# A change to a kernel

A Trainium2 kernel in raw Bass. Each change is traced through the code before it is run; then its result is given, and at the end why.

## The inputs

From the reference program:

~~~python
kernel_name = 'mk_pixart_resid_d1_seqx_r8_bc4d80'
~~~

The reference program's inputs, by name, type and shape:

~~~text
x: float32 [16, 128, 128]
ctx_1024: float32 [16, 128, 128]
cond_1024: float32 [16, 128]
L0_xcond_fusion_W: float32 [128, 256]
L0_xcond_fusion_b: float32 [128]
L0_xcond_ln_gamma: float32 [128]
L0_xcond_ln_beta: float32 [128]
L0_ffn_Wq: float32 [128, 128]
L0_ffn_bq: float32 [128]
L0_ffn_Wk: float32 [128, 128]
L0_ffn_bk: float32 [128]
L0_ffn_Wv: float32 [128, 128]
L0_ffn_bv: float32 [128]
L0_ffn_Wo: float32 [128, 128]
L0_ffn_bo: float32 [128]
L0_ffn_router_w: float32 [128, 1]
L0_ffn_router_b: float32 [1]
L0_ffn_W1: float32 [4, 128, 512]
L0_ffn_b1: float32 [4, 512]
L0_ffn_W2: float32 [4, 512, 128]
L0_ffn_b2: float32 [4, 128]
L0_ffn_ln1_g: float32 [128]
L0_ffn_ln1_b: float32 [128]
L0_ffn_ln2_g: float32 [128]
L0_ffn_ln2_b: float32 [128]
~~~

## The kernel

This version passes the check below. Parts that the changes do not touch are left out, as marked.

~~~python
from contextlib import ExitStack
import concourse.bass as bass
from concourse import mybir
F32 = mybir.dt.float32
BF16 = mybir.dt.bfloat16
F32R = mybir.dt.float32r
I32 = mybir.dt.int32
U32 = mybir.dt.uint32
ALU = mybir.AluOpType
ACT = mybir.ActivationFunctionType
AX = mybir.AxisListType
P = 128
# ... lines 13 to 15 left out
NHEAD = 16
HD = P // NHEAD
# ... lines 18 to 24 left out
VW = 32
R_COND, R_GAMMA, R_BETA, R_FB, R_BQ, R_BK, R_G1, R_B1LN, R_BV, R_B1 = 0, 4, 5, 6, 7, 8, 9, 10, 11, 12
NVEC = R_B1 + NE * FC
STEPS = 8
# ... lines 29 to 31 left out
PAIRS = STEPS // 2
def build(nc, x, ctx_w, cond, fusion_w, fusion_b, ln_gamma, ln_beta, wq, bq, wk, bk, wv, bv, wo, bo,
          router_w, router_b, w1, b1, w2, b2, ln1_g, ln1_b, ln2_g, ln2_b, out):
    B, S, D = x.shape
# ... lines 36 to 38 left out
    SCALE = float(HD) ** -0.5
    with ExitStack() as stack:
        def sb(name, shape, dt=F32):
            return stack.enter_context(nc.sbuf_tensor(name, shape, dt))
# ... lines 43 to 48 left out
        ident = sb("ident", [P, P])
        rw_s = sb("rw_s", [P, 1])
        ident_bf = sb("ident_bf", [P, P], BF16)
        row32 = sb("row32", [P, 32])
        pick = sb("pick", [P, 4, P], BF16)
        sel = sb("sel", [P, 4, NHEAD // 4, P], F32R)
# ... lines 55 to 67 left out
        with nc.sbuf_tensor("early", [P, 4, 4 * CHUNK], F32) as early:
            pass
        second_stacks = sb("second_stacks", [P, 2, NHEAD // 4, CHUNK], F32R)
        late = sb("late", [P, 2 * 4 * CHUNK])
        s_buf = early[:, 0, :].rearrange("p (i c) -> p i c", i=4)
# ... lines 73 to 90 left out
        q_st, k_st = ([sb(n, [P, NHEAD // 4, CHUNK], F32R), second_stacks[:, i, :, :]]
                      for i, n in enumerate(("q_st", "k_st")))
        v_z = sb("v_z", [P, TPC * NHEAD * VW + 3 * (VW + HD)])
        ones_z = sb("ones_z", [P, 4, VW])
        bv_cols = sb("bv_cols", [P, P])
        def v_block(t, hh):
            at = (t * NHEAD + hh) * VW
            return v_z[:, at:at + VW]
        def v_dims(j):
            at = j * (VW + HD)
            return v_z[:, at:at + TPC * 4 * 4 * VW].rearrange("p (n y) -> p n y", y=4 * VW)[:, :, 0:HD]
        mneg = sb("mneg", [P, 2, 4, 32], BF16)
        mnegT = sb("mnegT", [P, 2, P], BF16)
        probs = sb("probs", [P, 2, NHEAD, P])
# ... lines 105 to 129 left out
        before = sb("before", [P, NT + 1, NE])
# ... lines 131 to 133 left out
        used = sb("used", [1, NE], I32)
        have, left, taken = sb("have", [1, NE]), sb("left", [1, NE]), sb("taken", [1, NE])
        cut, fresh = sb("cut", [1, len(PHASES) - 1, NE + 1]), sb("fresh", [1, NE])
        jump = sb("jump", [1, NE - 1])
        past, shift = sb("past", [1, MOST, NE - 1]), sb("shift", [1, MOST, NE - 1])
        expert, moved = sb("expert", [1, MOST]), sb("moved", [1, MOST])
        steer = sb("steer", [1, 3, NS], I32)
        IN_LATE = 15
        rows_a = late[:, 0:IN_LATE * ROW].rearrange("p (i c) -> p i c", c=ROW)
        rows_b = x_rows[:, :, :].rearrange("p t c -> p (t c)")[:, 0:(NS - IN_LATE) * ROW].rearrange("p (i c) -> p i c", c=ROW)
        def sorted_tile(i):
            return rows_b[:, i - IN_LATE, :] if i >= IN_LATE else rows_a[:, i, :]
        b1_bc = a_both[:, :, :, :, :].rearrange("p d i t c -> p (d i t c)")
        b2_bc = ctx_rows[:, :, :].rearrange("p l c -> p (l c)")
        space = h[0]
        hid = space[:, 0:1024].rearrange("p (i c) -> p i c", i=2)
        hidT = space[:, 1024:2048].rearrange("p (i c) -> p i c", i=2)
        space = h[1]
        xs = space[:, 0:512].rearrange("p (i c) -> p i c", i=4)
        acc = space[:, 512:1024].rearrange("p (i c) -> p i c", i=4)
        acc_st = space[:, 1024:1048].rearrange("p (i c) -> p i c", i=4)
# ... lines 155 to 161 stand in the diff
        sc_p mx_r mT_p mT_s st_p exp_r pv_p att_r bv_c bvo_p bo_r wo_p r1_r xh1_r xh1T_p xaT_s key_p mask_r
        blank_r blanked consts cum_r rank_p place_r scattered0 scattered1 scattered2 scattered3 steer_r
        xsT_p xs_r hid_p hid_r hidT_p relu_r y_p acc_r acc_p acc_rs_r o_r dve2""".split()
        s = {n: sem(n) for n in names}
        x_in = [s[f"x_in{i}"] for i in range(NG)]
        tile_in = [sem(f"tile_in{i}") for i in range(NS)]
        scattered = [s[f"scattered{g}"] for g in range(NG)]
        def col(r):
            return vec[:, r:r + 1]
        def tiles(ap):
            return ap.rearrange("p (t c) -> p t c", c=P)
        def chunk_of(k):
            c = (k % STEPS) // 2
            return slice(c * CHUNK, (c + 1) * CHUNK)
        class Chain:
            def __init__(self, eng, sm, base=0):
                self.eng, self.sm, self.base, self.n = eng, sm, base, 0
            def mark(self, ins):
                ins.then_inc(self.sm, 1)
                self.n += 1
            def then(self, ins):
# ... lines 183 to 194 left out
        class Coefficients:
# ... lines 196 to 212 left out
            def link(self, i):
# ... lines 214 to 222 left out
                if i == 1:
                    return dve.scalar_tensor_tensor(out=w, in0=mdif, scalar=0.25, in1=mdif,
                                                    op0=ALU.mult, op1=ALU.mult)
                if i == 2:
                    return dve.scalar_tensor_tensor(out=v, in0=m2, scalar=1.0 / P, in1=w,
                                                    op0=ALU.mult, op1=ALU.add)
                if i == 3:
                    return dve.tensor_scalar(w.bitcast(U32), v.bitcast(U32), 1, None, ALU.logical_shift_right)
                if i == 4:
                    return dve.tensor_scalar(y.bitcast(I32), w.bitcast(I32), -1.0, RSQRT_MAGIC,
                                             ALU.mult, ALU.add)
                if i < 11:
                    step, j = divmod(i - 5, 3)
                    half, one_and_half = RSQRT_STEPS[step]
                    if j == 0:
                        return dve.scalar_tensor_tensor(out=w, in0=y, scalar=-half, in1=y,
                                                        op0=ALU.mult, op1=ALU.mult)
                    if j == 1:
                        return dve.tensor_tensor(w, w, v, ALU.mult)
                    return dve.scalar_tensor_tensor(out=self.rstd if step else y, in0=w, scalar=one_and_half,
                                                    in1=y, op0=ALU.add, op1=ALU.mult)
                return dve.scalar_tensor_tensor(out=self.nmr, in0=msum, scalar=-0.5, in1=self.rstd,
                                                op0=ALU.mult, op1=ALU.mult)
        def normalise(dve, dst, src, slot, first=0, between=None):
            for i in range(TPC):
                last = dve.tensor_scalar(dst(i), src(i), co[:, slot, 0, first + i:first + i + 1],
                                         co[:, slot, 1, first + i:first + i + 1], ALU.mult, ALU.add)
# ... lines 250 to 264 left out
        def _(sp):
            xr = x.rearrange("b s d -> s b d")
            r = 0
            for v in (cond[0:LAYERS, :], ln_gamma, ln_beta, fusion_b, bq, bk, ln1_g, ln1_b, bv,
                      b1.rearrange("e (c d) -> (e c) d", d=P)):
                v2 = v if len(v.shape) == 2 else v.rearrange("(o d) -> o d", o=1)
# ... lines 271 to 273 left out
                sp.dma_start(vec_rows[r:r + v2.shape[0], :], v2).then_inc(s["vec_in"], 16)
                r += v2.shape[0]
# ... lines 276 to 280 left out
            for t, v in ((bo_bc, bo), (g2_bc, ln2_g), (b2ln_bc, ln2_b), (rb_bc, router_b)):
                sp.dma_start(t[:, :], v.rearrange("(o d) -> o d", o=1).to_broadcast([P, v.shape[0]])).then_inc(s["bc_in"], 16)
# ... lines 283 to 288 left out
            sp.dma_start(table.ap().rearrange("(k p) c -> p k c", p=P),
                         blank[:, :].unsqueeze(1).to_broadcast([P, ROWS // P, ROW])).then_inc(s["blanked"], 16)
            sp.wait_ge(s["prep_T"], 1)
            sp.dma_start(b2_bc, b2.rearrange("(o e) d -> o (e d)", o=1).to_broadcast([P, NE * P])).then_inc(s["b12_in"], 16)
            sp.wait_ge(s["s_ready"], LAYERS * STEPS)
            sp.dma_start(b1_bc, b1.rearrange("(o e) f -> o (e f)", o=1).to_broadcast([P, NE * DFF])).then_inc(s["b12_in"], 16)
            for i in range(NS):
                b = phase_of(i)
                if i == first_slot[b]:
                    sp.wait_ge(s["steer_r"], b + 1)
                    for g in range(PHASES[b - 1][0] + 1 if b else 0, PHASES[b][0] + 1):
                        sp.wait_ge(scattered[g], 16 * TPC)
                row = sp.value_load(steer[0:1, 2, i:i + 1], min_val=0, max_val=ROWS - P)
                sp.dma_start(sorted_tile(i), table.ap()[bass.ds(row, P), :]).then_inc(tile_in[i], 16)
            sp.wait_ge(s["out_done"], 16 * NS)
        @block.gpsimd
        def _(pool):
            pool.memset(ident[:, :], 0.0).then_inc(s["ident_done"], 1)
            pool.memset(ident_bf[:, :], 0.0).then_inc(s["ident_done"], 1)
            pool.wait_ge(s["ident_done"], 2)
            for m in (ident[:, :], ident_bf[:, :]):
# ... lines 310 to 325 stand in the diff
                wait(pool, "s_ready", n - 2)
                for d in ((k % 2,) if dirs == 1 else (0, 1)):
                    keep = slice(1, P) if d == 0 else slice(0, P - 1)
                    pool.tensor_scalar(a_buf[d][:, (k // 2) % 2, :, keep], tiles(keep_buf[:, i, :])[:, :, keep],
                                       CLAMP_HI, CLAMP_LO, ALU.min, ALU.max).then_inc(s["decay"], 1)
            LN_LINKS = 8
            def layer_norm(l, j):
                m = l * PAIRS + j
                def after(i):
                    pool.wait_ge(s["ln_p"], LN_LINKS * m + i)
                slot = j % PAIRS
                mean_e, mean_o = pair_st[:, slot, :, 1], pair_st[:, slot, :, 4]
                diff, v, var4, r = (ln_tmp[:, i, :] for i in range(4))
                wait(pool, "st_r", m + 1)
                pool.tensor_tensor(diff, mean_e, mean_o, ALU.subtract).then_inc(s["ln_p"], 1)
                pool.tensor_tensor(ln_sum[:, :, :], pair_st[:, slot, :, 1:3], pair_st[:, slot, :, 4:6],
                                   ALU.add).then_inc(s["ln_p"], 1)
                after(1)
                pool.tensor_tensor(var4, diff, diff, ALU.mult).then_inc(s["ln_p"], 1)
                after(2)
                pool.tensor_scalar(v, ln_sum[:, :, 1], 4.0 / P, 4.0 * EPS, ALU.mult, ALU.add).then_inc(s["ln_p"], 1)
                after(4)
                pool.tensor_tensor(v, v, var4, ALU.add).then_inc(s["ln_p"], 1)
                after(5)
                pool.tensor_tensor(r, v, minus_half[:, :], ALU.pow).then_inc(s["ln_p"], 1)
                after(6)
                if m >= PAIRS:
                    for k in (2 * j, 2 * j + 1):
                        wait(pool, *norm_done(l - 1, k))
                pool.tensor_scalar(pair_co[:, slot, 0, :], r, -2.0, 1.0, ALU.mult, ALU.mult).then_inc(s["ln_p"], 1)
                pool.tensor_tensor(pair_co[:, slot, 1, :], ln_sum[:, :, 0], r, ALU.mult).then_inc(s["ln_p"], 1)
                after(8)
                pool.sem_inc(s["coef"], 1)
            for j in range(PAIRS):
                decay(0, 2 * j, dirs=2)
                if j >= 1:
                    layer_norm(0, j - 1)
            for l in range(1, LAYERS):
                for j in range(PAIRS):
                    decay(l, 2 * j)
# ... lines 366 to 372 stand in the diff
            pool.wait_ge(s["consts"], 1)
            pool.affine_select(out=low_tri[:, :], in_=ones_f[:, :], compare_op=ALU.is_gt, fill=0.0, base=0,
                               pattern=[[1, P]], channel_multiplier=-1).then_inc(s["consts"], 1)
            for e in range(NE):
                pool.memset(which[:, :, e:e + 1], float(e)).then_inc(s["consts"], 1)
                pool.memset(before[:, 0, e:e + 1], float(REGION * e // P)).then_inc(s["consts"], 1)
            pool.iota(pay[:, :, 2 * P:ROW].bitcast(I32), pattern=[[P, NT], [0, ROW - 2 * P]], base=0,
                      channel_multiplier=1).then_inc(s["consts"], 1)
            for b in range(len(PHASES)):
                pool.iota(room[0:1, b, :], pattern=[[-REGION, NE]], base=P - 1 if b == len(PHASES) - 1 else 0,
                          channel_multiplier=0).then_inc(s["consts"], 1)
            pool.iota(row0[0:1, :], pattern=[[P, MOST]], base=0, channel_multiplier=0).then_inc(s["consts"], 1)
            pool.iota(per_slot[0:1, :, :], pattern=[[P, MOST], [0, NE - 1]], base=0,
                      channel_multiplier=0).then_inc(s["consts"], 1)
            for b in range(len(PHASES) - 1):
                pool.memset(cut[:, b, 0:1], 0.0).then_inc(s["consts"], 1)
                pool.memset(cut[:, b, NE:NE + 1], float(P * PHASES[b][1])).then_inc(s["consts"], 1)
            LINKS = 8
            def coefficients(n, slot):
                def after(i):
                    pool.wait_ge(s["norm_p"], LINKS * n + i)
# ... lines 394 to 399 left out
                pool.tensor_tensor(var4, diff, diff, ALU.mult).then_inc(s["norm_p"], 1)
                after(2)
                pool.tensor_scalar(v, norm_sum[:, :, 1], 4.0 / P, 4.0 * EPS, ALU.mult, ALU.add).then_inc(s["norm_p"], 1)
# ... lines 403 to 407 left out
                pool.tensor_scalar(norm_co[:, slot, 0, :], r, 2.0, 1.0, ALU.mult, ALU.mult).then_inc(s["norm_p"], 1)
                pool.tensor_tensor(norm_co[:, slot, 1, :], norm_sum[:, :, 0], r, ALU.mult).then_inc(s["norm_p"], 1)
                after(8)
                pool.sem_inc(s["norm_co_r"], 1)
            def residual(g):
                pool.wait_ge(s["xn_r"], g + 1)
                wait(pool, "r1_r", g - 1)
                pool.tensor_tensor(xnb[:, g % 2, :, :], xn[:, :, :], bo_bc[:, :].unsqueeze(1).to_broadcast([P, TPC, P]),
                                   ALU.add).then_inc(s["xnb_r"], 1)
            def skip_rows(g):
                pool.wait_ge(s["x1_r"], g + 1)
                pool.tensor_tensor(pay[:, TPC * g:TPC * g + TPC, P:2 * P], x1[:, :, :],
                                   b2ln_bc[:, :].unsqueeze(1).to_broadcast([P, TPC, P]), ALU.add).then_inc(s["x1b_r"], 1)
# ... lines 421 to 454 left out
            def spread(p):
                pool.wait_ge(s["acc_r"], min(2 * p + 2, NS))
                wait(pool, "acc_rs_r", p)
                pool.tensor_scalar(acc_var[:, :], acc_mv[:, p % 4, :, 1], EPS, 1.0, ALU.add, ALU.mult).then_inc(s["acc_p"], 1)
# ... lines 459 to 479 left out
        def _(pe):
            def turn(dst, src, n=P):
                return pe.transpose(dst, src, ident[0:n, 0:n])
            pe.wait_ge(s["ident_done"], 4)
# ... lines 484 to 486 left out
            last.then_inc(s["prep_T"], 1)
            pe.wait_ge(s["vec_in"], 16 * 10)
            turn(bank[1][:, 0:NVEC], vec_rows[:, :], NVEC).then_inc(s["prep_T"], 1)
            def turn_x(c):
                pe.wait_ge(s["x_norm"], c + 1)
                for t in range(TPC):
                    last = turn(rows_bank(c)[:, t * P:(t + 1) * P], n_buf[:, c, t, :])
                last.then_inc(s["x_rowsT"], 1)
            def gate_in(l, k, layer0=False):
                n = l * STEPS + k
                if layer0:
                    wait(pe, "b_r", n - 2)
                    pe.wait_ge(s["x_cols"], k // 2 + 1)
                    pe.matmul(u_bank(k, True)[:, :], gate_wT[:, 0, 0:P], xT[:, chunk_of(k)],
                              start=True, stop=True).then_inc(s["u_ready"], 2)
                    return
                wait(pe, "b_r", n - 1)
                wait(pe, "h_ready", n - STEPS + 1)
                pe.matmul(u_bank(k, False)[:, :], gate_wT[:, l, 0:P], h[k % 2][:, chunk_of(k)],
                          start=True, stop=True).then_inc(s["u_ready"], 1)
            def to_rows(l, k):
                n, m = l * STEPS + k, l * PAIRS + k // 2
                if l == 0 and 0 <= k < 4:
                    pe.wait_ge(s["x_cols"], k + 1)
                wait(pe, "s_ready", n + 1)
                if m >= 2:
                    wait(pe, *norm_done(l, k - 4))
# ... lines 514 to 521 stand in the diff
            def to_cols(l, k):
                n = l * STEPS + k
                wait(pe, *norm_done(l, k))
                wait(pe, "h_ready", n)
                for t in range(TPC):
                    last = turn(cols_bank[:, t * P:(t + 1) * P], n_buf[:, k % 4, t, :])
# ... lines 528 to 534 stand in the diff
                    to_rows(l, 2 * j - 2)
                if first <= j - 3 < last:
                    to_cols(l, 2 * j - 6)
                if not layer0:
                    gate_in(l, 2 * j + 1)
                if first <= j - 1 < last:
                    to_rows(l, 2 * j - 1)
                if first <= j - 3 < last:
                    to_cols(l, 2 * j - 5)
            for j in range(PAIRS):
                window(0, j, layer0=True)
                for c in ((1, 2), (3,), (), ())[j]:
                    turn_x(c)
                if j == 1:
                    pe.wait_ge(s["fw_in"], 16)
                    for a in range(2):
                        last = turn(bank[6][:, a * P:(a + 1) * P], fw_rows[:, a, :])
                    last.then_inc(s["prep_T"], 1)
                    pe.wait_ge(s["prep_cols"], 3)
            for l in range(1, LAYERS):
                for j in range(PAIRS):
                    window(l, j, first=-PAIRS)
            def fusion(g, dst=bank[6]):
                if g:
                    pe.wait_ge(s["qs_act"], 4 * g)
                    pe.wait_ge(s["h_ready"], LAYERS * STEPS)
                    pe.wait_ge(s["s_ready"], LAYERS * STEPS)
                pe.matmul(dst[:, :], fwT[:, 0, :], h[0][:, g * CHUNK:(g + 1) * CHUNK], start=True, stop=False)
                pe.matmul(dst[:, :], fwT[:, 1, :], h[1][:, g * CHUNK:(g + 1) * CHUNK], start=False,
                          stop=True).then_inc(s["fus_p"], 1)
            def turn_fusion(g, dst=bank[7]):
                pe.wait_ge(s["fus_s"], g + 1)
                for t in range(TPC):
                    last = turn(dst[:, t * P:(t + 1) * P], fus[:, t * P:(t + 1) * P])
                last.then_inc(s["fusT_p"], 1)
            def turn_xn(g, dst=bank[7]):
                pe.wait_ge(s["xn_r"], g + 1)
                for t in range(TPC):
                    last = turn(dst[:, t * P:(t + 1) * P], xn[:, t, :])
                last.then_inc(s["xnT_p"], 1)
            def keys(g, dst=bank[7]):
                pe.wait_ge(s["xnT_s"], g + 1)
                pe.matmul(dst[:, :], wk_s[:, :], xnT[:, :], start=True, stop=True).then_inc(s["k_p"], 1)
            def queries(g, dst=bank[6]):
                wait(pe, "v_r", g)
                pe.matmul(dst[:, :], wq_s[:, :], xnT[:, :], start=True, stop=True).then_inc(s["q_p"], 1)
            def stack_bank(g, j):
                return bank[j] if g == 0 else bank[7 - j % 2]
            def stack_keys(g):
                for j in range(4):
# ... lines 585 to 590 left out
                    for lo, src in enumerate((k_hi, k_lo)):
                        last = pe.matmul(stack_bank(g, j)[:, :], sel[:, lo, j, :], src[:, :], start=(lo == 0), stop=(lo == 1))
                    last.then_inc(s["ks_p"], 1)
            def stack_queries(g):
                for j in range(4):
# ... lines 596 to 601 left out
                    for lo, src in enumerate((q_hi, q_lo)):
                        last = pe.matmul(stack_bank(g, j)[:, :], sel[:, 2 + lo, j, :], src[:, :], start=(lo == 0), stop=(lo == 1))
                    last.then_inc(s["qs_p"], 1)
            def values(g, dst=bank[6]):
                pe.wait_ge(s["fus_s"], min(g + 2, NG))
                for t in range(TPC):
                    last = pe.matmul(dst[:, t * P:(t + 1) * P], xnT[:, t * P:(t + 1) * P], wv_s[:, :],
                                     start=True, stop=True)
                last.then_inc(s["v_p"], 1)
            def head_rows(h, i, t):
                at = 32 * (2 * i + h)
                return slice(at, at + 32), slice(t * P, (t + 1) * P)
# ... lines 614 to 622 left out
            def score_step(n, h):
# ... lines 624 to 632 left out
                for j in range(4):
# ... lines 634 to 641 left out
                    for i in range(2):
                        rows, at = head_rows(1 - h, i, t)
                        last = pe.matmul(exp_banks[:, i, j, :], pick[rows, j, :], mnegT[rows, n % 2, :],
# ... lines 645 to 697 left out
            to_rows(LAYERS - 1, STEPS - 2)
            pe.wait_ge(s["h_ready"], (LAYERS - 1) * STEPS + 2)
            pe.wait_ge(s["b_r"], LAYERS * STEPS)
            fusion(0, bank[0])
            to_cols(LAYERS - 1, STEPS - 6)
            to_rows(LAYERS - 1, STEPS - 1)
            to_cols(LAYERS - 1, STEPS - 5)
            turn_fusion(0, bank[1])
            to_cols(LAYERS - 1, STEPS - 4)
            to_cols(LAYERS - 1, STEPS - 3)
            turn_xn(0, bank[0])
            pe.wait_ge(s["attw_in"], 64)
            keys(0, bank[1])
            queries(0, bank[0])
            to_cols(LAYERS - 1, STEPS - 2)
            to_cols(LAYERS - 1, STEPS - 1)
            pe.wait_ge(s["mask_done"], 3)
            stack_keys(0)
            stack_queries(0)
            pe.wait_ge(s["bv_c"], 1)
            pe.matmul(bank[4][:, 0:P], bv_cols[:, :], wo_s[:, :], start=True, stop=True).then_inc(s["bvo_p"], 1)
            fusion(1)
            for half in range(HALVES):
# ... lines 721 to 727 stand in the diff
                if t == 1 and g < NG - 1:
                    keys(g + 1)
                if t == 2 and 1 <= g < NG - 1:
                    back_to_cols(g - 1)
                if t == 3 and g < NG - 2:
                    fusion(g + 2)
                if n >= 1:
                    weighted_values(n - 1)
                if t == 2 and g == NG - 1:
                    router(g - 1)
                score_step(n, 1)
                if t == 0:
                    values(g)
                if t == 1 and g < NG - 1:
                    queries(g + 1)
                if t == 2 and 1 <= g < NG - 1:
                    router(g - 1)
                if t == 2 and g < NG - 1:
                    stack_queries(g + 1)
                if t == 3 and g < NG - 2:
# ... lines 748 to 781 left out
            def output(i):
                at = chosen.pop(i)
                dst = bank[(7, 4)[i % 2]][:, 0:P]
# ... lines 785 to 788 left out
                pe.matmul(dst, xs[:, i % 4, :], ident[:, :], is_transpose=True, start=True, stop=False)
                pe.wait_ge(s["relu_r"], i + 1)
                for c in range(FC):
                    last = pe.matmul(dst, hidT[:, i % 2, c * P:(c + 1) * P], w2_s[:, bass.ds(at + c * P, P)],
# ... lines 793 to 795 left out
            weighted_values(NT - 1)
            for i in range(-1, NS + 1):
                if i + 2 < NS:
                    turn_tile(i + 2)
                if i + 1 in first_slot[:-1]:
                    pe.wait_ge(s["steer_r"], phase_of(i + 1) + 1)
                if 0 <= i + 1 < NS:
                    hidden(i + 1)
                if i == 2:
                    back_to_cols(NG - 1)
                if i == 3:
                    router(NG - 1)
                if 0 <= i < NS:
                    turn_hidden(i)
                if 0 <= i - 1 < NS:
                    output(i - 1)
                if i == -1:
                    project(NG - 1)
                if i == 4:
                    ranks(NG - 1)
        @block.scalar
# ... lines 817 to 822 stand in the diff
            act.activation(vec[:, :], bank[1][:, 0:NVEC], ACT.Identity)
            act.activation(neg_gamma[:, :], bank[1][:, R_GAMMA:R_GAMMA + 1], ACT.Identity, scale=-1.0)
            act.activation(neg_beta[:, :], bank[1][:, R_BETA:R_BETA + 1], ACT.Identity, scale=-1.0)
            act.activation(gate_wT[:, :, P + 1], bank[1][:, R_COND:R_COND + LAYERS], ACT.Identity, scale=-1.0)
            act.activation(gate_wT[:, :, P], bank[1][:, R_COND:R_COND + LAYERS], ACT.Identity).then_inc(s["prep_cols"], 1)
            act.wait_ge(s["prep_cols"], 2)
            def x_cols(c):
                act.wait_ge(s["x_rowsT"], c + 1)
                act.activation(xT[:, c * CHUNK:(c + 1) * CHUNK], rows_bank(c)[:, :], ACT.Identity).then_inc(s["x_cols"], 1)
            def gates(l, k, layer0=False):
                n, i = l * STEPS + k, k % 4
                dirs = 2 if layer0 else 1
                wait(act, "u_ready", n + dirs)
                wait(act, "decay", n - 2)
                src = u_bank(k, layer0)[:, :]
                w = gate_wT[:, l]
                sign = 1.0 if layer0 else -1.0
                act.activation(keep_buf[:, i, :], src, ACT.Sigmoid, bias=w[:, P + 1:P + 2],
                               scale=-sign).then_inc(s["keep_r"], dirs)
                act.activation(src, src, ACT.Tanh, bias=w[:, P:P + 1], scale=sign).then_inc(s["gated"], dirs)
            def norm(l, k):
                wait(act, "coef", l * PAIRS + k // 2 + 1)
                wait(act, "cols_ready", l * STEPS + k - 3)
                slot, at = (k // 2) % PAIRS, TPC * (k % 2)
                for i in range(TPC):
                    last = act.activation(n_buf[:, k % 4, i, :], rows_bank(k)[:, i * P:(i + 1) * P], ACT.Identity,
                                          scale=pair_co[:, slot, 0, at + i:at + i + 1],
                                          bias=pair_co[:, slot, 1, at + i:at + i + 1])
                last.then_inc(s["n_act"], 1)
            def affine(l, k):
                wait(act, "cols_ready", l * STEPS + k + 1)
                act.activation(h[k % 2][:, chunk_of(k)], cols_bank[:, :], ACT.Identity,
                               scale=neg_gamma[:, :], bias=neg_beta[:, :]).then_inc(s["h_ready"], 1)
            def window(l, j, first=0, last=PAIRS, layer0=False):
                gates(l, 2 * j, layer0)
                if first <= j - 3 < last:
                    norm(l, 2 * j - 5)
                    affine(l, 2 * j - 6)
                if not layer0:
                    gates(l, 2 * j + 1)
                if first <= j - 2 < last and j % 2:
                    norm(l, 2 * j - 4)
                if first <= j - 3 < last:
                    affine(l, 2 * j - 5)
            x_cols(0)
            for j in range(PAIRS):
                window(0, j, layer0=True)
                for c in ((1, 2), (3,), (), ())[j]:
                    x_cols(c)
                if j == 1:
# ... lines 873 to 878 stand in the diff
            def fusion(g, src=bank[6]):
                act.wait_ge(s["fus_p"], g + 1)
                wait(act, "x1b_r", g)
                wait(act, "xn_r", g)
                act.activation(fus[:, :], src[:, :], ACT.Identity, scale=-1.0, bias=col(R_FB)).then_inc(s["fus_s"], 1)
            def xn_cols(g, src=bank[7]):
                act.wait_ge(s["xnT_p"], g + 1)
                wait(act, "v_p", g)
                act.activation(xnT[:, :], src[:, :], ACT.Identity).then_inc(s["xnT_s"], 1)
            def key_cols(g, src=bank[7]):
                act.wait_ge(s["k_p"], g + 1)
                act.activation(k_hi[:, :], src[:, :], ACT.Identity, bias=col(R_BK)).then_inc(s["k_hi_r"], 1)
            def query_cols(g, src=bank[6]):
                act.wait_ge(s["q_p"], g + 1)
                act.activation(q_hi[:, :], src[:, :], ACT.Identity, bias=col(R_BQ)).then_inc(s["q_hi_r"], 1)
            def stack_bank(g, j):
                return bank[j] if g == 0 else bank[7 - j % 2]
            def key_stacks(g):
                for j in range(4):
                    act.wait_ge(s["ks_p"], 4 * g + j + 1)
                    act.activation(k_st[g % 2][:, j, :], stack_bank(g, j)[:, :], ACT.Identity).then_inc(s["ks_act"], 1)
            def query_stacks(g):
                for j in range(4):
                    act.wait_ge(s["qs_p"], 4 * g + j + 1)
                    act.activation(q_st[g % 2][:, j, :], stack_bank(g, j)[:, :], ACT.Identity).then_inc(s["qs_act"], 1)
            def value_rows(g):
# ... lines 905 to 911 stand in the diff
                last.then_inc(s["v_r"], 1)
            def shift_rows(n):
                act.wait_ge(s["mT_p"], n + 1)
                act.activation(mnegT[:, n % 2, :], max_banks[:, 0, 0, :], ACT.Identity).then_inc(s["mT_s"], 1)
            def exp_half(n, h):
                wait(act, "pv_p", n - 1)
                act.wait_ge(s["st_p"], HALVES * n + h + 1)
                act.activation(probs[:, n % 2, 1 - h::2, :].rearrange("p (j i) q -> p j i q", i=2),
                               exp_banks.rearrange("p i j q -> p j i q"), ACT.Exp, scale=SCALE).then_inc(s["exp_r"], 1)
            def xa_cols(g):
                act.wait_ge(s["xh1T_p"], g + 1)
                act.activation(xaT[:, :], bank[5][:, :], ACT.Identity, scale=col(R_G1),
                               bias=col(R_B1LN)).then_inc(s["xaT_s"], 1)
            norm(LAYERS - 1, STEPS - 5)
            fusion(0, bank[0])
            affine(LAYERS - 1, STEPS - 6)
            norm(LAYERS - 1, STEPS - 3)
            affine(LAYERS - 1, STEPS - 5)
            affine(LAYERS - 1, STEPS - 4)
            norm(LAYERS - 1, STEPS - 2)
            norm(LAYERS - 1, STEPS - 1)
            affine(LAYERS - 1, STEPS - 3)
# ... lines 934 to 936 left out
            affine(LAYERS - 1, STEPS - 2)
            affine(LAYERS - 1, STEPS - 1)
            key_stacks(0)
            act.activation(bv_cols[:, :], ident[:, :], ACT.Identity, scale=0.0, bias=col(R_BV)).then_inc(s["bv_c"], 1)
# ... lines 941 to 967 left out
            def tile_cols(i):
                act.wait_ge(s["xsT_p"], i + 1)
                wait(act, "y_p", i - 3)
                act.activation(xs[:, i % 4, :], bank[6][:, 0:P], ACT.Identity, scale=col(R_G1),
# ... lines 972 to 977 left out
                if i + 2 < NS:
                    tile_cols(i + 2)
                if i == 2:
                    xa_cols(NG - 1)
                if i >= 0:
                    relu(i)
        @block.vector
        def _(dve):
            ch = Chain(dve, s["dve1"])
            def no_link(n=1):
                pass
            def x_stats(chunks):
                for i, c in enumerate(chunks):
                    dve.wait_ge(x_in[c], 16)
                    token_stats(dve, ch, lambda t: x_rows[:, TPC * c + t, :], 2, TPC * i)
                return Coefficients(dve, ch, 2, TPC * len(chunks))
            def x_norm(chunks, links):
                ch.then(links.finish())
                for i, c in enumerate(chunks):
                    normalise(dve, lambda t: n_buf[:, c, t, :], lambda t: x_rows[:, TPC * c + t, :],
# ... lines 998 to 1015 stand in the diff
                wait(dve, "gated", n + dirs)
                wait(dve, "s_ready", n)
                dve.scalar_tensor_tensor(out=b_bank[:, :], in0=keep_buf[:, i, :], scalar=1.0, in1=u_bank(k, layer0)[:, :],
                                         op0=ALU.subtract, op1=ALU.mult).then_inc(s["b_r"], dirs)
            def scan(l, k, layer0=False):
                n, d = l * STEPS + k, k % 2
                wait(dve, "b_r", n + 1)
                wait(dve, "decay", n + (2 if layer0 and d == 0 else 1))
                wait(dve, "rows_ready", n - 3)
                a = a_buf[d][:, (k // 2) % 2, :, :].rearrange("p t c -> p (t c)")
                b, out_s = b_bank[:, :], s_buf[:, k % 4, :]
                if d:
                    a, b, out_s = a[:, ::-1], b[:, ::-1], out_s[:, ::-1]
                dve.tensor_tensor_scan(out_s, a, b, 0.0, ALU.mult, ALU.add).then_inc(s["s_ready"], 1)
            def stats(l, k):
                wait(dve, "rows_ready", l * STEPS + k + 1)
                slot = (k // 2) % PAIRS
                for i in range(TPC):
                    last = dve.bn_stats(pair_st[:, slot, TPC * (k % 2) + i, :], rows_bank(k)[:, i * P:(i + 1) * P])
                if k % 2:
                    last.then_inc(s["st_r"], 1)
            def norm(l, k):
                wait(dve, "coef", l * PAIRS + k // 2 + 1)
                if l == 0 and k == 0:
                    dve.wait_ge(s["x_rowsT"], NG)
                wait(dve, "cols_ready", l * STEPS + k - 3)
                slot, at = (k // 2) % PAIRS, TPC * (k % 2)
                for i in range(TPC):
                    last = dve.tensor_scalar(n_buf[:, k % 4, i, :], rows_bank(k)[:, i * P:(i + 1) * P],
                                             pair_co[:, slot, 0, at + i:at + i + 1],
                                             pair_co[:, slot, 1, at + i:at + i + 1], ALU.mult, ALU.add)
# ... lines 1047 to 1072 left out
            for j in range(PAIRS):
                links = x_stats((3,)) if j == 0 else None
                window(0, j, layer0=True, side=links)
                if j == 0:
                    x_norm((3,), links)
# ... lines 1078 to 1080 left out
            class Norm:
# ... lines 1082 to 1089 left out
                def finish(self, ch, dst, name):
                    ch.then(self.co.finish())
                    normalise(dve, dst, self.src, 2).then_inc(s[name], 1)
            class SharedNorm:
# ... lines 1094 to 1098 left out
                def finish(self, dst, name):
                    dve.wait_ge(s["norm_co_r"], self.n + 1)
                    for i in range(TPC):
                        last = dve.tensor_scalar(dst(i), self.src(i), norm_co[:, self.slot, 0, i:i + 1],
                                                 norm_co[:, self.slot, 1, i:i + 1], ALU.mult, ALU.subtract)
# ... lines 1104 to 1129 left out
            def maxima(n, h):
# ... lines 1131 to 1133 left out
                dve.tensor_reduce(mneg[:, n % 2, h::2, 0:4], max_banks, AX.X, ALU.max, negate=True).then_inc(s["mx_r"], 1)
            def attended(ch, n):
# ... lines 1136 to 1140 left out
                dve.tensor_tensor(att[:, t * P:(t + 1) * P], bank[4][:, 0:P], sums[:, :],
                                  ALU.mult).then_inc(s["att_r"], 1)
# ... lines 1143 to 1150 left out
            def route(ch, g):
# ... lines 1152 to 1159 left out
                dve.tensor_tensor(mask[:, TPC * g:TPC * g + TPC, :], kf[:, :].unsqueeze(2).to_broadcast([P, TPC, NE]),
                                  which[:, :, :], ALU.is_equal).then_inc(s["mask_r"], 1)
            def places(ch, g):
                dve.wait_ge(s["rank_p"], g + 1)
                ch.then(dve.tensor_tensor(ranked[:, :, :], bank[5][:, 8:24].rearrange("p (t e) -> p t e", e=NE),
                                          mask[:, TPC * g:TPC * g + TPC, :], ALU.mult))
                ch.then(dve.tensor_reduce(kf[:, :], ranked[:, :, :], AX.X, ALU.add))
                dve.tensor_copy(place[:, TPC * g:TPC * g + TPC], kf[:, :]).then_inc(s["place_r"], 1)
            def steering(ch, b):
                n, at = PHASES[b][1], slice(first_slot[b], first_slot[b + 1])
# ... lines 1170 to 1176 left out
                else:
                    dve.tensor_scalar(jump[:, :], have[:, 0:NE - 1], -1.0, float(REGION), ALU.mult, ALU.add)
                    ch.then(dve.tensor_copy(left[:, :], have[:, :]))
                for e in range(1, NE - 1):
                    ch.then(dve.tensor_tensor(left[:, e:e + 1], left[:, e:e + 1], left[:, e - 1:e], ALU.add))
                ch.then(dve.tensor_tensor(past[:, 0:n, :], per_slot[0:1, 0:n, :],
                                          left[:, 0:NE - 1].unsqueeze(1).to_broadcast([1, n, NE - 1]), ALU.is_ge))
                ch.then(dve.tensor_tensor(shift[:, 0:n, :], past[:, 0:n, :],
                                          jump[:, :].unsqueeze(1).to_broadcast([1, n, NE - 1]), ALU.mult))
                dve.tensor_reduce(expert[:, 0:n], past[:, 0:n, :], AX.X, ALU.add)
                ch.then(dve.tensor_reduce(moved[:, 0:n], shift[:, 0:n, :], AX.X, ALU.add))
                if b:
                    dve.scalar_tensor_tensor(out=steer[:, 2, at], in0=moved[:, 0:n], scalar=taken[:, 0:1], in1=row0[0:1, 0:n],
                                             op0=ALU.add, op1=ALU.add)
                else:
                    dve.tensor_tensor(steer[:, 2, at], moved[:, 0:n], row0[0:1, 0:n], ALU.add)
                dve.tensor_scalar(steer[:, 0, at], expert[:, 0:n], float(DFF), None, ALU.mult)
                dve.tensor_scalar(steer[:, 1, at], expert[:, 0:n], float(P), None, ALU.mult).then_inc(s["steer_r"], 1)
                if b + 1 == len(PHASES):
                    return
                ch.then(dve.tensor_scalar(cut[:, b, 1:NE], left[:, 0:NE - 1], float(P * n), None, ALU.min))
                if b:
                    ch.then(dve.tensor_tensor(fresh[:, :], cut[:, b, 1:NE + 1], cut[:, b, 0:NE], ALU.subtract))
                    ch.then(dve.tensor_tensor(taken[:, :], taken[:, :], fresh[:, :], ALU.add))
# ... lines 1201 to 1209 stand in the diff
            dve.wait_ge(s["bvo_p"], 1)
            dve.tensor_tensor(bo_bc[:, :], bank[4][:, 0:P], bo_bc[:, :], ALU.add).then_inc(s["bo_r"], 1)
            front_rows(1)
            front, norms = SharedNorm(0, 0, x1_tile), 1
            dve.wait_ge(s["consts"], 2 + 2 * NE + 3 + len(PHASES) + 2 * (len(PHASES) - 1))
            for n in range(NT):
                g, t = divmod(n, TPC)
                if n + 1 < NT:
                    maxima(n + 1, 0)
                if t == 1 and g < NG - 1:
                    low_keys(g + 1)
                if n >= 1:
                    attended(ch, n - 1)
                if t == 1 and g == NG - 1:
                    finish_first(g - 1, first)
                if n + 1 < NT:
                    maxima(n + 1, 1)
                if t == 0:
                    if g < NG - 1:
                        finish_front(g + 1, front)
# ... lines 1230 to 1260 left out
            def finished(ch, i):
                dve.wait_ge(s["acc_rs_r"], i // 2 + 1)
                rows = sorted_tile(i)
                ch.then(dve.scalar_tensor_tensor(out=acc[:, i % 4, :], in0=acc[:, i % 4, :],
                                                 scalar=acc_mv[:, i // 2 % 4, i % 2, 0:1], in1=g2_bc[:, :],
                                                 op0=ALU.subtract, op1=ALU.mult))
                dve.scalar_tensor_tensor(out=rows[:, 0:P], in0=acc[:, i % 4, :], scalar=acc_rs[:, i // 2 % 4, i % 2:i % 2 + 1],
                                         in1=rows[:, P:2 * P], op0=ALU.mult, op1=ALU.add).then_inc(s["o_r"], 1)
# ... lines 1269 to 1292 left out
def kernel(**inputs):
# ... lines 1294 to 1299 left out
    for name in _INS:
        a = _np.ascontiguousarray(inputs[name])
        arrays[f"in_{name}_dram"] = a
        args.append(nc.dram_tensor(f"in_{name}_dram", a.shape, _mybir.dt.from_np(a.dtype), kind="ExternalInput").ap())
    shape = _np.shape(inputs["x"])
    args.append(nc.dram_tensor("out_dram", shape, _mybir.dt.float32, kind="ExternalOutput").ap())
# ... lines 1306 to 1308 left out
~~~

## The check

Each version is built for the chip and then run in the instruction-level simulator with its race detector on. The run must end, and the outputs must be finite and agree with the reference within bounds. A version can fail by a data race, a semaphore race, a deadlock, NaN or inf, wrong values, a read of memory that it has not written, or a refusal by the build. The simulator fills memory that was never written with NaN and refuses most reads of bytes that still belong to an earlier tile.

## Change 1, to the kernel above

~~~diff
--- before.py
+++ after.py
@@ -155,7 +155,7 @@
         acc_mv = space[:, 1048:1064].rearrange("p (k i c) -> p k i c", k=4, i=2)
         acc_var, acc_rs = space[:, 1064:1066], space[:, 1066:1074].rearrange("p (k i) -> p k i", k=4)
         names = """x_in0 x_in1 x_in2 x_in3 ctx_in vec_in fw_in rw_in attw_in bc_in b12_in w1_in w2_in out_done
-        ident_done pool_init mask_done x_norm x_rowsT x_cols prep_T prep_cols
+        ident_done pool_init sel_z vz_z mask_done x_norm x_rowsT x_cols prep_T prep_cols
         u_ready keep_r gated b_r decay s_ready rows_ready st_r ln_p coef n_dve n_act cols_ready h_ready dve1
         fus_p fus_s fusT_p x1_r xn_r xnT_p xnT_s q_p q_hi_r q_lo_r k_p k_hi_r k_lo_r v_p v_r
         ks_p ks_act qs_p qs_act xnb_r x1b_r norm_st_r norm_p norm_co_r
@@ -310,16 +310,11 @@
                 pool.affine_select(out=m, in_=m, compare_op=ALU.not_equal, fill=1.0, base=0,
                                    pattern=[[-1, P]], channel_multiplier=1).then_inc(s["ident_done"], 1)
             pool.memset(blank[:, :], 1.0).then_inc(s["blank_r"], 1)
-            pool.sem_inc(s["pool_init"], 1)
-            for d in range(2):
-                pool.memset(h[d][:, :], 0.0).then_inc(s["pool_init"], 1)
             pool.memset(minus_half[:, :], -0.5)
             pool.memset(a_buf[0][:, :, :, 0:1], 0.0).then_inc(s["pool_init"], 1)
             pool.memset(a_buf[1][:, :, :, P - 1:P], 0.0).then_inc(s["pool_init"], 1)
-            pool.memset(sel[:, :, :, :].bitcast(F32), 0.0).then_inc(s["pool_init"], 1)
             pool.memset(mneg[:, :, :, :], 0.0).then_inc(s["pool_init"], 1)
             pool.memset(ones_z[:, :, :], 0.0).then_inc(s["pool_init"], 1)
-            pool.memset(v_z[:, :], 0.0).then_inc(s["pool_init"], 1)
             def decay(l, k, dirs=1):
                 n, i = l * STEPS + k, k % 4
                 wait(pool, "keep_r", n + dirs)
@@ -366,7 +361,7 @@
                     decay(l, 2 * j + 1)
                     layer_norm(l, j - 1)
             layer_norm(LAYERS - 1, PAIRS - 1)
-            pool.wait_ge(s["pool_init"], 9)
+            pool.wait_ge(s["pool_init"], 4)
             for j in range(4):
                 pool.memset(ones_z[:, j, j * HD:(j + 1) * HD], 1.0).then_inc(s["pool_init"], 1)
             pool.memset(ones_f[:, :], 1.0).then_inc(s["consts"], 1)
@@ -514,8 +509,10 @@
                 src = h[k % 2][:, chunk_of(k)]
                 for t in range(TPC):
                     dst = rows_bank(k)[:, t * P:(t + 1) * P]
-                    pe.matmul(dst, s_buf[:, k % 4, t * P:(t + 1) * P], ident[:, :], is_transpose=True,
-                              start=True, stop=False)
+                    last = pe.matmul(dst, s_buf[:, k % 4, t * P:(t + 1) * P], ident[:, :], is_transpose=True,
+                                     start=True, stop=(n < STEPS))
+                    if n < STEPS:
+                        continue
                     last = pe.matmul(dst, src[:, t * P:(t + 1) * P], ident[:, :], is_transpose=True,
                                      start=False, stop=True)
                 last.then_inc(s["rows_ready"], 1)
@@ -528,7 +525,6 @@
                 last.then_inc(s["cols_ready"], 1)
             turn_x(0)
             pe.wait_ge(s["prep_cols"], 2)
-            pe.wait_ge(s["pool_init"], 3)
             def window(l, j, first=0, last=PAIRS, layer0=False):
                 gate_in(l, 2 * j, layer0)
                 if first <= j - 1 < last:
@@ -721,7 +717,7 @@
                 maxima_of(0, half)
             turn_fusion(1)
             turn_shift(0)
-            pe.wait_ge(s["pool_init"], 13)
+            pe.wait_ge(s["pool_init"], 8)
             for n in range(NT):
                 g, t = divmod(n, TPC)
                 score_step(n, 0)
@@ -817,6 +813,9 @@
         def _(act):
             act.wait_ge(s["ident_done"], 4)
             act.activation(key[:, :], ident[:, 0:TPC], ACT.Sigmoid)
+            zeros = ident[:, :].unsqueeze(1)
+            act.activation(sel[:, :, :, :].rearrange("p a j c -> p (a j) c"), zeros.to_broadcast([P, NHEAD, P]),
+                           ACT.Identity, scale=0.0).then_inc(s["sel_z"], 1)
             act.wait_ge(s["prep_T"], 1)
             act.activation(gate_wT[:, :, 0:P], tiles(bank[0][:, :]), ACT.Identity).then_inc(s["prep_cols"], 1)
             act.wait_ge(s["prep_T"], 2)
@@ -873,6 +872,12 @@
                     act.wait_ge(s["prep_T"], 3)
                     act.activation(fwT[:, :, :], bank[6][:, 0:2 * P].rearrange("p (a h) -> p a h", a=2),
                                    ACT.Identity).then_inc(s["prep_cols"], 1)
+                if j == 3:
+                    whole = v_z.shape[1] // P
+                    act.activation(v_z[:, 0:whole * P].rearrange("p (n c) -> p n c", c=P), zeros.to_broadcast([P, whole, P]),
+                                   ACT.Identity, scale=0.0).then_inc(s["vz_z"], 1)
+                    act.activation(v_z[:, whole * P:], ident[:, 0:v_z.shape[1] - whole * P], ACT.Identity,
+                                   scale=0.0).then_inc(s["vz_z"], 1)
             for l in range(1, LAYERS):
                 for j in range(PAIRS):
                     window(l, j, first=-PAIRS)
@@ -905,7 +910,7 @@
                 act.wait_ge(s["v_p"], g + 1)
                 wait(act, "pv_p", TPC * g)
                 if g == 0:
-                    act.wait_ge(s["pool_init"], 9)
+                    act.wait_ge(s["vz_z"], 2)
                 for j in range(4):
                     src = bank[6][:, :].rearrange("p (n y) -> p n y", y=4 * HD)[:, :, j * HD:(j + 1) * HD]
                     last = act.activation(v_dims(j), src, ACT.Identity)
@@ -998,18 +1003,19 @@
                               2, TPC * i).then_inc(s["x_norm"], 1)
             for chunks in ((0,), (1, 2)):
                 x_norm(chunks, x_stats(chunks))
-            dve.wait_ge(s["ident_done"], 4)
-            dve.reduce_sum(row32[:, :], ident[:, :].rearrange("p (i c) -> p c i", c=32),
-                           AX.X).then_inc(s["mask_done"], 1)
-            dve.wait_ge(s["mask_done"], 1)
-            dve.tensor_copy(pick[:, :, :], row32[:, 0:4].unsqueeze(2).to_broadcast([P, 4, P])).then_inc(s["mask_done"], 1)
-            dve.wait_ge(s["pool_init"], 6)
-            eye = ident[:, :].rearrange("p (h d) -> p h d", d=HD).unsqueeze(2).to_broadcast([P, NHEAD, 2, HD])
-            for i, b in enumerate((slice(0, 2), slice(2, 4), slice(0, 4, 2), slice(1, 4, 2))):
-                blocks = sel[:, i, :, :].rearrange("p j (i b d) -> p (j i) b d", b=4, d=HD)[:, :, b, :]
-                last = dve.tensor_scalar(blocks, eye, 1.0, None, ALU.mult)
-            last.then_inc(s["mask_done"], 1)
-            dve.wait_ge(s["pool_init"], 5)
+            dve.wait_ge(s["pool_init"], 2)
+            def masks():
+                dve.wait_ge(s["ident_done"], 4)
+                dve.reduce_sum(row32[:, :], ident[:, :].rearrange("p (i c) -> p c i", c=32),
+                               AX.X).then_inc(s["mask_done"], 1)
+                dve.wait_ge(s["mask_done"], 1)
+                dve.tensor_copy(pick[:, :, :], row32[:, 0:4].unsqueeze(2).to_broadcast([P, 4, P])).then_inc(s["mask_done"], 1)
+                dve.wait_ge(s["sel_z"], 1)
+                eye = ident[:, :].rearrange("p (h d) -> p h d", d=HD).unsqueeze(2).to_broadcast([P, NHEAD, 2, HD])
+                for i, b in enumerate((slice(0, 2), slice(2, 4), slice(0, 4, 2), slice(1, 4, 2))):
+                    blocks = sel[:, i, :, :].rearrange("p j (i b d) -> p (j i) b d", b=4, d=HD)[:, :, b, :]
+                    last = dve.tensor_scalar(blocks, eye, 1.0, None, ALU.mult)
+                last.then_inc(s["mask_done"], 1)
             def inflow(l, k, layer0=False):
                 n, i = l * STEPS + k, k % 4
                 dirs = 2 if layer0 else 1
@@ -1201,9 +1207,10 @@
                 else:
                     ch.then(dve.tensor_tensor(taken[:, :], cut[:, b, 1:NE + 1], cut[:, b, 0:NE], ALU.subtract))
             ch = Chain(dve, s["dve2"])
+            masks()
             low_keys(0, bank[1])
             low_queries(0, bank[0])
-            dve.wait_ge(s["pool_init"], 9)
+            dve.wait_ge(s["pool_init"], 4)
             for half in range(HALVES):
                 maxima(0, half)
             dve.wait_ge(s["bc_in"], 16 * 4)
~~~

### Trace

1. Hunks in order.
   - `names`: adds `sel_z`, `vz_z`.
   - Pool start: drops the `sem_inc` and the memsets of `h[0]`, `h[1]`, `sel`, `v_z`, which drops five `pool_init` increments.
   - Pool later: wait 9 becomes 4.
   - PE `to_rows`: for `n < STEPS` the second accumulating transpose, which reads `h`, is skipped; `stop` follows.
   - PE: `pool_init` wait 3 goes; wait 13 becomes 8.
   - ACT start: writes zeros to `sel` from `ident` with scale 0, raises `sel_z`.
   - ACT layer 0, j == 3: writes zeros to `v_z` in two pieces, raises `vz_z` twice.
   - ACT `value_rows`: waits `vz_z` 2 instead of `pool_init` 9.
   - DVE: mask building becomes `masks()`, with `sel_z` in place of `pool_init` 6; early wait 5 becomes 2.
   - DVE: `masks()` is called just before `low_keys(0, ...)`; wait 9 becomes 4.

2. Counts of `pool_init`. Old order: sem_inc 1, `h` 2 and 3, `a_buf` 4 and 5, `sel` 6, `mneg` 7, `ones_z` 8, `v_z` 9, four `ones_z` blocks to 13. New order: `a_buf[0]` 1, `a_buf[1]` 2, `mneg` 3, `ones_z` 4, then blocks 5 to 8. DVE's wait 2 covers both `a_buf` edges. Its wait 4 before `maxima` covers `mneg`. Pool's wait 4 covers the `ones_z` memset before the 1.0 blocks. PE's wait 8 covers all the blocks. Every increment comes from Pool's queue, which the Trainium skill's PSUM page lists as strict FIFO, and increments 5 to 8 are issued only after Pool itself has seen 4. No other engine contributes, so each threshold names one set of writes.

3. Who reads `h` before a writer exists? `to_rows` in the window of layer 1 runs with k = -2 at j = 0: n = 8 - 2 = 6, below 8, so it skips `h`. k = -1 gives n = 7, also skipped. At l = 1, k = 0, n = 8, and `h[0][:, chunk_of(0)]` is read. Before it `gate_in(1, 0)` executed `wait(pe, "h_ready", n - STEPS + 1)`, that is 1, which `affine(0, 0)` supplies. At l = 1, k = 7, n = 15 and the wait was for 8. The layer 0 `gate_in` uses `xT`, not `h`. Each `h[d]` gets four chunks of 512 columns, the whole 2048, before `fusion` or the later aliases `hid`, `xs` use it. No unwritten read of `h` follows.

4. The skipped transpose in detail. For n = 0, t = 0 to 3: `last` is the transpose of `s_buf` with start and stop both true, then `continue`. After t = 3 `last.then_inc(s["rows_ready"], 1)` is on the fourth instruction; matmuls complete in program order by the Trainium skill's tensor engine page, so the increment covers all four. Each `start` clears the written bits of the bank, not its data, and nothing accumulates later onto the earlier quarters. Adding a zero `h` was the old value, so the number is unchanged.

5. Does dropping PE's read of `h` in layer 0 or its wait 3 open a write hazard? The wait guarded only blank and the `h` memsets. `affine(0, k)` is now the first writer of its chunk, and no Pool memset is left to collide with. In layer 1, `affine` waits `cols_ready`, after the transpose of rows that came from the PE reads of that chunk. Closed.

6. `minus_half` has no increment of its own. It is still issued ahead of the two `a_buf` memsets; DVE's wait for 2 precedes every `scan`, and `s_ready`, `rows_ready`, `st_r` lead back to `layer_norm` on Pool. The chain carries the same ordering as with 5.

7. New ACT write of `sel`. Shape [128, 4, 4, 128], rearranged to [128, 16, 128]; the input is `ident` broadcast to [P, NHEAD = 16, P]. Both are SBUF, FP32 in and F32R out, the form `key_stacks` uses for `k_st`. `act.wait_ge(s["ident_done"], 4)` precedes it, and `ident` holds 0 or 1, so 0.0 times it is a finite zero. `sel_z` is raised by that very instruction.

8. `masks()` on DVE waits `ident_done` 4, reduces `row32`, waits `mask_done` 1, writes `pick`, waits `sel_z` 1, then fills `sel` with four `tensor_scalar`s, the last raising `mask_done` to 3. Zeros therefore land before ones. PE's `pe.wait_ge(s["mask_done"], 3)` stands before `stack_keys(0)`, the first use of `sel`; `pick` is first used in `score_step`, later still.

9. Can moving `masks()` close a cycle? PE waits for `mask_done` 3 after `keys(0)`, `queries(0)` and the last `to_cols`. DVE reaches `masks()` after its recurrence and front work, immediately ahead of `low_keys(0, bank[1])`. `stack_keys(0)` consumes `k_lo`, which `low_keys` makes, so all DVE work before `low_keys` already had to finish without `stack_keys`. `masks()` itself needs only Pool's start and ACT's third instruction. There is no cycle. The bodies between are partly left out, but they are untouched by the diff.

10. `v_z` size. TPC is CHUNK / P; the four turns of a 512-column bank give TPC = 4. Then 4 * 16 * 32 + 3 * (32 + 8) = 2168 columns. `whole` = 16, the first piece covers 0 to 2047, the second 2048 to 2167, 120 columns, read from `ident[:, 0:120]`. Coverage is complete, with two increments for `vz_z` 2.

11. Order of `v_z` use. ACT issues the zeros in layer 0, raises `vz_z`, and in `value_rows(0)` waits 2 before writing `v_dims`. PE reads after `v_r`, which follows that wait. `v_z` is declared after `late`, in its own allocation, and had been zeroed at the kernel's start, so no earlier tenant is visible in the printed lines. PE's wait 8 need not cover it.

12. DVE's dropped early `ident_done` and `sel` waits: between there and `masks()` the printed DVE code (`inflow`, `scan`, `stats`, `norm`) reads neither `ident`, `sel` nor `pick`. Two additional semaphores stay under the 256 on the core, of which some are reserved. A hidden wait on `pool_init` above 8 would hang, but none is printed.

13. Weighing: no fault is established. The riskiest new access is DVE's filling of `sel` over ACT's zeros, closed by `dve.wait_ge(s["sel_z"], 1)`, and PE's first reading of it, closed by the `mask_done` wait for 3. The first read of `h` is closed by the `h_ready` wait in `gate_in`. The forecast is a pass.

Verdict before the run: it passes the check (chance of passing: 88 in 100).

### Result

The version passed the check. It also gave the right result on a Trainium2 chip.

## Why change 1 passed

A near version produced NaN or inf:

~~~text
NonfiniteError: bank4 has 16384 nan elements, 100%
~~~

From that version to this one:

~~~diff
--- before.py
+++ after.py
@@ -511,6 +511,6 @@
                     dst = rows_bank(k)[:, t * P:(t + 1) * P]
                     last = pe.matmul(dst, s_buf[:, k % 4, t * P:(t + 1) * P], ident[:, :], is_transpose=True,
-                                     start=True, stop=(l == 0))
-                    if l == 0:
+                                     start=True, stop=(n < STEPS))
+                    if n < STEPS:
                         continue
                     last = pe.matmul(dst, src[:, t * P:(t + 1) * P], ident[:, :], is_transpose=True,
~~~

The weakest point is which `to_rows` calls skip the `h` term. The pipeline is skewed: layer 0's windows reach only k = 0 to 5. The last two layer 0 steps are issued from `window(1, 0, first=-PAIRS)` as `to_rows(1, -2)` and `to_rows(1, -1)`, with n = 6 and 7. `if n < STEPS:` skips the term there too.

The near version tested `l == 0`, so those two calls also ran the accumulating transpose of `src = h[k % 2][:, chunk_of(k)]`. `chunk_of` gives chunk 3 for both. The `h` memsets are gone, and `affine(1, -2)` and `affine(1, -1)` write chunk 3 only later, from these very rows. The simulator's NaN fill was therefore added into PSUM. The message's 16384 elements equal 128 × 128, one transposed tile. That bank4 is one of these destinations is likely, since `rows_bank` is not printed.

From n = 8 on, `wait(pe, "h_ready", n - STEPS + 1)` in `gate_in` puts the write first. Before the change, the zeroed `h` made the extra term harmless. The deciding rule, that unwritten memory holds NaN, comes from the stated check; the message shows its effect. The near version on a chip: not run.

The trace in hindsight. The forecast was right. Step 3 decided it: it ran k = -2 and -1 in layer 1's first window, found n = 6 and 7, and saw both skip `h`, exactly where the near version broke. Step 13 ranks the filling of `sel` as the riskiest access, while the near run failed on `h`; its closing line for `h` holds. Step 9 leaned on left-out DVE bodies and step 12 on the absence of a printed larger `pool_init` wait. The simulator pass settles those doubts for the simulator; the chip run shows a right result for that run.

To carry over. When an initialising memset is dropped because the first layer skips its read, check that the skip tests the true step index, since a skewed pipeline can issue the first layer's last steps under the next layer's loop variable.
